# A change to a kernel

A Trainium2 kernel in Tile for eight cores. Each change is traced through the code before it is run; then its result is given, and at the end why.

## The inputs

From the reference program:

~~~python
kernel_name = 'mk_prb_d2_jaxref_r4_605626'
~~~

The reference program's inputs, by name, type and shape, before any split over the cores:

~~~text
L0_attn_x: bfloat16 [2, 2048, 256]
L0_attn_Wq: bfloat16 [256, 256]
L0_attn_bq: bfloat16 [256]
L0_attn_Wk: bfloat16 [256, 256]
L0_attn_bk: bfloat16 [256]
L0_attn_Wv: bfloat16 [256, 256]
L0_attn_bv: bfloat16 [256]
L0_attn_Wo: bfloat16 [256, 256]
L0_attn_bo: bfloat16 [256]
L0_ffn_router_w: bfloat16 [8, 256]
L0_ffn_w1: bfloat16 [8, 256, 512]
L0_ffn_w2: bfloat16 [8, 512, 256]
L1_attn_Wq: bfloat16 [256, 256]
L1_attn_bq: bfloat16 [256]
L1_attn_Wk: bfloat16 [256, 256]
L1_attn_bk: bfloat16 [256]
L1_attn_Wv: bfloat16 [256, 256]
L1_attn_bv: bfloat16 [256]
L1_attn_Wo: bfloat16 [256, 256]
L1_attn_bo: bfloat16 [256]
L1_ffn_Wg: bfloat16 [8, 256]
L1_ffn_W1: bfloat16 [8, 512, 256]
L1_ffn_W2: bfloat16 [8, 256, 512]
L1_ffn_W3: bfloat16 [8, 512, 256]
~~~

## The kernel

This version passes the check below.

~~~python
import numpy as np
import concourse.bass as bass
import concourse.tile as tile
from concourse import mybir
from concourse.libnrt import PhysicalAddress, get_dma_mask_from_physical, logical_to_physical_core_id
from concourse.kernels.custom_comms.mesh import (
    tile_mesh_allgather_device,
    tile_mesh_alltoall_device,
)
F32, F16, BF16 = mybir.dt.float32, mybir.dt.float16, mybir.dt.bfloat16
ALU, ACT, AX = mybir.AluOpType, mybir.ActivationFunctionType, mybir.AxisListType
ALL8 = ("core_a", "core_b", "hbm")
GROUPS = [list(range(8))]
NE, NT, CAP, KSEL = 8, 4, 64, 512
ROUNDS = 7
EPS = 1e-5
def input_shard_spec():
    return {
        "L0_attn_x": ("core_a", ("core_b", "hbm"), None),
        "L1_ffn_W1": (ALL8, None, None),
        "L1_ffn_W2": (ALL8, None, None),
        "L1_ffn_W3": (ALL8, None, None),
    }
def _consts():
    p = np.arange(128)
    blk = (p[:, None] // 16 == np.arange(8)[None, :]).astype(np.float64)
    g = (p // 2) % 8
    hot = (g[:, None] == np.arange(8)[None, :]).astype(np.float64)
    hot = np.concatenate([hot, np.ones((128, 1))], 1)
    r = 2.0 * 9.0 ** -(np.arange(ROUNDS) + 1)
    offs = np.concatenate([(g[:, None] + 1) * r[None, :], np.zeros((128, 1))], 1)
    doff = offs[:, 1:] - offs[:, :-1]
    step = np.tile(np.repeat(r, 9), (128, 1))
    c32 = np.concatenate([blk, hot, offs, doff, step], 1).astype(np.float32)
    freq = 1.0 / 10000.0 ** np.array([0.0, 2.0])
    pos = (np.arange(8)[:, None, None] % 4) * 512 + np.arange(4)[None, None, :] * 128 + p[None, :, None]
    ang = pos[..., None] * freq
    batch = (np.arange(8)[:, None] // 4 == np.arange(8)[None, :] // 4).astype(np.float64)
    batch = np.broadcast_to(batch[:, None, :], (8, 128, 8))
    own = np.broadcast_to(np.eye(8)[:, None, :], (8, 128, 8))
    percore = np.concatenate(
        [np.cos(ang).reshape(8, 128, 8), np.sin(ang).reshape(8, 128, 8), batch, own], 2
    ).astype(np.float32)
    return c32, percore
def kernel(tc, ins, outs):
    nc = tc.nc
    out = outs[0]
    v, s, g, t, sy = nc.vector, nc.scalar, nc.gpsimd, nc.tensor, nc.sync
    c32_np, percore_np = _consts()
    c32_d = nc.inline_tensor(c32_np, name="c32_tab")
    pc_d = nc.inline_tensor(percore_np, name="percore_tab")
    from contextlib import ExitStack
    with ExitStack() as st:
        pool = lambda name, bufs, **k: st.enter_context(tc.tile_pool(name=name, bufs=bufs, **k))
        cst = pool("cst", 1)
        wts = pool("wts", 1)
        act = pool("act", 1)
        rot = pool("rot", 3)
        sm = pool("sm", 2)
        psA = pool("psA", 2, space=bass.MemoryType.PSUM)
        psR = pool("psR", 2, space=bass.MemoryType.PSUM)
        psB = pool("psB", 2, space=bass.MemoryType.PSUM)
        psC = pool("psC", 2, space=bass.MemoryType.PSUM)
        def T(p, shape, dt, name, **k):
            return p.tile(shape, dt, name=name, **k)
        def after(inst, prev):
            tc.add_manual_dep(inst.ins, prev.ins.name, mybir.DependencyInfo(mybir.DependencyClass.NoSync, mybir.DependencyReason.DATA))
            return inst
        def preload(func, prev=None):
            inst = s.preload_act_table(func)
            if prev is not None:
                after(inst, prev)
            return inst
        rsh = lambda a, p=128: a.rearrange("(k p) n -> p k n", p=p)
        x = T(act, [128, NT, 256], BF16, "x")
        xv = ins["L0_attn_x"][0].rearrange("(i p) d -> p i d", p=128)
        sy.dma_start(out=x[:, 0:2], in_=xv[:, 0:2])
        s.dma_start(out=x[:, 2:4], in_=xv[:, 2:4])
        preload(ACT.Exp)
        rw = T(cst, [16, 256], BF16, "rw")
        s.dma_start(out=rw[0:8, :], in_=ins["L0_ffn_router_w"][:, :])
        s.dma_start(out=rw[8:16, :], in_=ins["L1_ffn_Wg"][:, :])
        wqkv = T(wts, [128, 2, 768], BF16, "wqkv")
        for j, n in enumerate(["Wq", "Wk", "Wv"]):
            sy.dma_start(out=wqkv[:, :, j * 256 : j * 256 + 256], in_=rsh(ins["L0_attn_" + n][:, :]))
        bqkv = T(wts, [128, 768], BF16, "bqkv")
        for j, n in enumerate(["bq", "bk", "bv"]):
            sy.dma_start(out=bqkv[:, j * 256 : j * 256 + 256], in_=ins["L0_attn_" + n][:].partition_broadcast(128))
        c32 = T(cst, [128, 18 + 11 * ROUNDS], F32, "c32")
        blk, hot9 = c32[:, 0:8], c32[:, 8:17]
        offs = c32[:, 17 : 18 + ROUNDS]
        doff = c32[:, 18 + ROUNDS : 18 + 2 * ROUNDS]
        stepc = c32[:, 18 + 2 * ROUNDS : 18 + 11 * ROUNDS]
        w1s = T(wts, [128, NE, 2, 512], BF16, "w1s")
        w2s = T(wts, [128, NE, 4, 256], BF16, "w2s")
        n13 = T(wts, [128, 2, 4, 256], BF16, "n13")
        n2 = T(wts, [128, 2, 512], BF16, "n2")
        def load_expert(e):
            sy.dma_start(out=w1s[:, e], in_=rsh(ins["L0_ffn_w1"][e]))
            sy.dma_start(out=w2s[:, e], in_=rsh(ins["L0_ffn_w2"][e]))
        load_expert(0)
        pc = T(cst, [128, 32], F32, "pc")
        pid = sy.partition_id()
        sy.dma_start(out=pc[:], in_=pc_d[bass.ds(pid, 1), :, :].squeeze(0))
        sy.dma_start(out=c32[:], in_=c32_d[:, :])
        sy.dma_start(out=n13[:, 0], in_=rsh(ins["L1_ffn_W1"][0]))
        sy.dma_start(out=n13[:, 1], in_=rsh(ins["L1_ffn_W3"][0]))
        sy.dma_start(out=n2[:], in_=rsh(ins["L1_ffn_W2"][0]))
        load_expert(1)
        bo2 = T(wts, [128, 2, 256], BF16, "bo2")
        sy.dma_start(out=bo2[:, 0, :], in_=ins["L0_attn_bo"][:].partition_broadcast(128))
        sy.dma_start(out=bo2[:, 1, :], in_=ins["L1_attn_bo"][:].partition_broadcast(128))
        for e in range(2, NE):
            load_expert(e)
        wo = T(wts, [128, 2, 2, 256], BF16, "wo")
        sy.dma_start(out=wo[:, 0], in_=rsh(ins["L0_attn_Wo"][:, :]))
        sy.dma_start(out=wo[:, 1], in_=rsh(ins["L1_attn_Wo"][:, :]))
        wqkv1 = T(wts, [128, 2, 768], BF16, "wqkv1")
        for j, n in enumerate(["Wq", "Wk", "Wv"]):
            sy.dma_start(out=wqkv1[:, :, j * 256 : j * 256 + 256], in_=rsh(ins["L1_attn_" + n][:, :]))
        b1r = T(wts, [6, 128], BF16, "b1r")
        for j, n in enumerate(["bq", "bk", "bv"]):
            sy.dma_start(out=b1r[2 * j : 2 * j + 2, :], in_=ins["L1_attn_" + n][:].rearrange("(k p) -> k p", p=128))
        onesb = T(cst, [128, 128], BF16, "onesb")
        identb = T(cst, [128, 128], BF16, "identb")
        onest = T(cst, [128, 128], F16, "onest")
        identt = T(cst, [128, 128], F16, "identt")
        trit = T(cst, [128, 128], F16, "trit")
        onesft = T(cst, [128, 128], F32, "onesft")
        identft = T(cst, [128, 128], F32, "identft")
        iott = T(cst, [128, CAP], F16, "iott")
        def diag(o, i, op=ALU.is_equal):
            g.affine_select(out=o[:], in_=i[:], pattern=[[1, 128]], compare_op=op, fill=0.0, base=0, channel_multiplier=-1)
        g.memset(onesb[:], 1.0)
        diag(identb, onesb)
        nhalf = T(cst, [128, NT], F32, "nhalf")
        g.memset(nhalf[:], -0.5)
        g.memset(onest[:], 1.0)
        diag(identt, onest)
        diag(trit, onest, ALU.is_gt)
        g.iota(iott[:], pattern=[[1, CAP]], base=0, channel_multiplier=0, allow_small_or_imprecise_dtypes=True)
        z512 = T(cst, [128, 128], F32, "z512")
        def late_constants():
            g.memset(onesft[:], 1.0)
            diag(identft, onesft)
            g.memset(z512[:], 1.0 / 512)
            g.memset(phalf[:], 0.5)
            g.tensor_copy(out=hotc[:], in_=hot9)
        hotc = T(cst, [128, 9], F16, "hotc")
        ident, tri, ones, iota, identf, onesf = identt[:], trit[:], onest[:], iott[:], identft[:], onesft[:]
        def ln_stats(src):
            stats = T(sm, [128, 6], F32, "stats", bufs=4)
            v.bn_stats(out=stats[:], in_=src)
            return stats
        def ln_aggr(mv, i, stats):
            v.bn_aggr(out=mv[:, i, :], in_=stats[:])
        def ln_root(mv, rstd, i0, n):
            rs = rstd[:, i0 : i0 + n]
            v.tensor_scalar(out=rs, in0=mv[:, i0 : i0 + n, 1], scalar1=EPS, scalar2=None, op0=ALU.add)
            g.tensor_tensor(out=rs, in0=rs, in1=nhalf[:, 0:n], op=ALU.pow)
        def ln_bias(mv, rstd, i, n=1):
            nb = T(sm, [128, n], F32, "nb")
            v.scalar_tensor_tensor(out=nb[:], in0=mv[:, i : i + n, 0], scalar=-1.0, in1=rstd[:, i : i + n], op0=ALU.mult, op1=ALU.mult)
            return nb
        def ln_act(src, dst, nb, rstd, i, j=0):
            s.activation(out=dst[:, i, :], in_=src, func=ACT.Identity, scale=rstd[:, i : i + 1], bias=nb[:, j : j + 1])
        def ln_apply(src, dst, mv, rstd, i, eng):
            eng.tensor_scalar(out=dst[:, i, :], in0=src, scalar1=mv[:, i, 0:1], scalar2=rstd[:, i : i + 1], op0=ALU.subtract, op1=ALU.mult)
        def warm(n):
            pw = T(psC, [128, 4, 128], F32, "pw", tag="c")
            for _ in range(n):
                t.matmul(pw[:], lhsT=onesb[:], rhs=onesb[:].unsqueeze(1).to_broadcast([128, 4, 128]), start=True, stop=True)
        def transpose_pair(dst, src, i0, idn, dt, eng):
            pp = T(psC, [128, 2, 256], dt, "pp", tag="c")
            for ii in range(2):
                for k in range(2):
                    t.transpose(pp[:, k, ii * 128 : ii * 128 + 128], src[:, i0 + ii, k * 128 : k * 128 + 128], idn)
            return eng(dst[:, :, i0 * 128 : i0 * 128 + 256], pp[:])
        vcopy = lambda o, i: v.tensor_copy(out=o, in_=i)
        scopy = lambda o, i: s.copy(out=o, in_=i)
        wrg = T(cst, [128, 2, 16], BF16, "wrg")
        xT = T(act, [128, 2, 512], BF16, "xT", tag="xT")
        xn = T(act, [128, NT, 256], F16, "xn")
        xnT = T(act, [128, 2, 512], F16, "xnT")
        mv0 = T(act, [128, NT, 2], F32, "mv0")
        rstd0 = T(act, [128, NT], F32, "rstd0")
        qkv = T(act, [128, NT, 768], F16, "qkv", tag="qkv")
        qT = T(act, [128, 2, 512], F16, "qT")
        mine = T(wts, [128, 3, 1024], BF16, "mine")
        share13 = T(wts, [128, 8, 2, 1024], BF16, "share13")
        share2 = T(wts, [128, 8, 1024], BF16, "share2")
        mm = T(act, [128, 2, 256], BF16, "mm")
        kva = T(act, [128, 8, 32], F32, "kva")
        bo1 = T(wts, [128, 256], F32, "bo1")
        bqk1 = T(cst, [128, 4], F32, "bqk1")
        wgrep = T(cst, [128, 2, 2, 8, 8, 2], BF16, "wgrep")
        steps = T(act, [128, ROUNDS, 9], F32, "steps")
        th = T(act, [128, ROUNDS + 1], F32, "th")
        doffr = T(act, [128, ROUNDS], F32, "doffr")
        phalf = T(cst, [128, 1], F32, "phalf")
        mk0 = T(act, [128, NT, 8], F16, "mk0")
        wr = T(act, [128, NT, 8], F32, "wr")
        f2 = lambda a: a.rearrange("p i e -> p (i e)")
        xg0 = T(act, [128, 2, 8, NT, CAP], F16, "xg0", tag="xg")
        ysc0 = T(act, [128, 4, NT, 256], F16, "ysc0", tag="ysc")
        def new_slots():
            P = T(act, [128, NT, 8, CAP], F16, "P")
            Pw = T(act, [128, NT, 8, CAP], F16, "Pw")
            PT = T(act, [128, NT, 4, 128], F16, "PT")
            return P, Pw, PT
        def positions(mk, windowed, meanwhile=lambda: None):
            pp = T(psC, [128, NT, 8], F32, "ppos", tag="c")
            t.matmul(f2(pp[:]), lhsT=tri, rhs=f2(mk[:]), start=True, stop=not windowed)
            if windowed:
                t.matmul(pp[:, 1::2, :], lhsT=ones, rhs=mk[:, 0::2, :], start=False, stop=True)
            pos = T(act, [128, NT, 8], F16, "pos")
            pos0 = T(sm, [128, NT, 8], F32, "pos0")
            v.tensor_scalar(out=pos0[:], in0=mk[:], scalar1=-1.0, scalar2=1024.0, op0=ALU.add, op1=ALU.mult)
            meanwhile()
            v.tensor_tensor(out=pos[:], in0=pp[:], in1=pos0[:], op=ALU.add)
            return pos
        def onehot(P, pos, i0, n, eng):
            eng.tensor_tensor(out=P[:, i0 : i0 + n], in0=iota.unsqueeze(1).unsqueeze(1).to_broadcast([128, n, 8, CAP]), in1=pos[:, i0 : i0 + n].unsqueeze(3).to_broadcast([128, n, 8, CAP]), op=ALU.is_equal)
        def weighted(Pw, P, w, i0, n, eng):
            eng.tensor_tensor(out=Pw[:, i0 : i0 + n], in0=P[:, i0 : i0 + n], in1=w[:, i0 : i0 + n].unsqueeze(3).to_broadcast([128, n, 8, CAP]), op=ALU.mult)
        def slots_t(PT, Pw, i0):
            pt_ = T(psC, [128, 2, 4, 128], F16, "ppt1", tag="c")
            for ii in range(2):
                for q in range(4):
                    t.transpose(pt_[:, ii, q, :], Pw[:, i0 + ii, 2 * q : 2 * q + 2, :].rearrange("p e c -> p (e c)"), ident)
            scopy(PT[:, i0 : i0 + 2], pt_[:])
        def rope(i):
            qk4 = qkv[:, i, 0:512].rearrange("p (h j) -> p h j", j=16)[:, :, 0:4].rearrange("p h (a b) -> p h a b", b=2)
            re, im = qk4[:, :, :, 0], qk4[:, :, :, 1]
            co = pc[:, 2 * i : 2 * i + 2].unsqueeze(1).to_broadcast([128, 32, 2])
            si = pc[:, 8 + 2 * i : 10 + 2 * i].unsqueeze(1).to_broadcast([128, 32, 2])
            a1, a2 = (T(sm, [128, 32, 2], F32, n) for n in ("ra1", "ra2"))
            b1, b2 = (T(sm, [128, 32, 2], F32, n) for n in ("rb1", "rb2"))
            g.tensor_tensor(out=a1[:], in0=re, in1=co, op=ALU.mult)
            g.tensor_tensor(out=a2[:], in0=im, in1=si, op=ALU.mult)
            g.tensor_tensor(out=b1[:], in0=re, in1=si, op=ALU.mult)
            g.tensor_tensor(out=b2[:], in0=im, in1=co, op=ALU.mult)
            g.tensor_tensor(out=re, in0=a1[:], in1=a2[:], op=ALU.subtract)
            g.tensor_tensor(out=im, in0=b1[:], in1=b2[:], op=ALU.add)
        def project0(i, on_act=False):
            pq = T(psB, [128, 512], F32, "pq", tag="b")
            pv = T(psC, [128, 256], F32, "pv", tag="c")
            for po_, c0, c1 in ((pq, 0, 512), (pv, 512, 768)):
                if on_act:
                    t.matmul(po_[:], lhsT=onesb[0:1, :], rhs=bqkv[0:1, c0:c1], start=True, stop=False)
                for k in range(2):
                    t.matmul(po_[:], lhsT=xnT[:, k, i * 128 : i * 128 + 128], rhs=wqkv[:, k, c0:c1], start=(k == 0 and not on_act), stop=(k == 1))
            def finish():
                for po_, c0, c1 in ((pq, 0, 512), (pv, 512, 768)):
                    if on_act:
                        scopy(qkv[:, i, c0:c1], po_[:])
                    else:
                        v.tensor_tensor(out=qkv[:, i, c0:c1], in0=po_[:], in1=bqkv[:, c0:c1], op=ALU.add)
                rope(i)
            return finish
        def router_logits():
            lgp = T(psC, [128, NT + 1, 8], F32, "lgp", tag="c")
            for k in range(2):
                t.matmul(lgp[:, NT, :], lhsT=onesb[:], rhs=wrg[:, k, 0:8], start=(k == 0), stop=(k == 1))
            for i in range(NT):
                for k in range(2):
                    t.matmul(lgp[:, i, :], lhsT=xT[:, k, i * 128 : i * 128 + 128], rhs=wrg[:, k, 0:8], start=(k == 0), stop=(k == 1))
            lg = T(act, [128, NT, 8], F32, "lg")
            top = T(act, [128, NT, 8], F32, "top")
            wsums = T(sm, [128, 8], F32, "wsums")
            mws = T(sm, [128, NT, 8], F32, "mws")
            v.tensor_copy(out=wsums[:], in_=lgp[:, NT, :])
            v.tensor_tensor(out=mws[:], in0=wsums[:].unsqueeze(1).to_broadcast([128, NT, 8]), in1=mv0[:, :, 0:1].to_broadcast([128, NT, 8]), op=ALU.mult)
            v.tensor_tensor(out=lg[:], in0=lgp[:, 0:NT, :], in1=mws[:], op=ALU.subtract)
            for i in range(NT):
                v.max(out=top[:, i, :], in_=lg[:, i, :])
            v.tensor_tensor(out=mk0[:], in0=lg[:], in1=top[:, :, 1:2].to_broadcast([128, NT, 8]), op=ALU.is_ge)
            return lg, top
        def router_exp(lg, top):
            g.tensor_tensor(out=lg[:], in0=lg[:], in1=top[:, :, 0:1].to_broadcast([128, NT, 8]), op=ALU.subtract)
            g.tensor_tensor(out=lg[:], in0=lg[:], in1=rstd0[:].unsqueeze(2).to_broadcast([128, NT, 8]), op=ALU.mult)
            s.activation(out=lg[:], in_=lg[:], func=ACT.Exp)
        def router_weights(lg):
            v.tensor_tensor(out=lg[:], in0=lg[:], in1=mk0[:], op=ALU.mult)
            den = T(sm, [128, NT], F32, "den")
            v.reduce_sum(out=den[:], in_=lg[:], axis=AX.X)
            v.reciprocal(out=den[:], in_=den[:])
            v.tensor_scalar(out=den[:], in0=den[:], scalar1=64.0, scalar2=None, op0=ALU.mult)
            v.tensor_tensor(out=wr[:], in0=lg[:], in1=den[:].unsqueeze(2).to_broadcast([128, NT, 8]), op=ALU.mult)
        def kv_product():
            kvp = T(psC, [128, 2, 128], F32, "kvp", tag="c")
            for h in range(2):
                for i in range(NT):
                    t.matmul(kvp[:, h, :], lhsT=qkv[:, i, 512 + h * 128 : 640 + h * 128], rhs=qkv[:, i, 256 + h * 128 : 384 + h * 128], start=(i == 0), stop=(i == NT - 1))
            kvm = T(sm, [128, 2, 8, 16], F32, "kvm")
            for h in range(2):
                v.tensor_tensor(out=kvm[:, h], in0=kvp[:, h, :].rearrange("p (b j) -> p b j", j=16), in1=blk.unsqueeze(2).to_broadcast([128, 8, 16]), op=ALU.mult)
            kvc = T(act, [128, 2, 16], F32, "kvc")
            v.reduce_sum(out=kvc[:], in_=kvm[:].rearrange("p h b j -> p h j b"), axis=AX.X)
            tile_mesh_allgather_device(tc, kva[:], kvc[:].rearrange("p h j -> p (h j)"), "R p f -> S p R f", replica_groups=GROUPS)
        def own_expert(j):
            pp = T(psB, [128, 1024], BF16, "ppw", tag="b")
            if j < 2:
                for k in range(2):
                    for a in range(4):
                        t.transpose(pp[:, k * 512 + a * 128 : k * 512 + a * 128 + 128], n13[:, j, a, k * 128 : k * 128 + 128], identb[:])
            else:
                for k in range(4):
                    for a in range(2):
                        t.transpose(pp[:, k * 256 + a * 128 : k * 256 + a * 128 + 128], n2[:, a, k * 128 : k * 128 + 128], identb[:])
            s.copy(out=mine[:, j, :], in_=pp[:])
        def share_up():
            tile_mesh_allgather_device(tc, share13[:].rearrange("p r j f -> p r (j f)"), mine[:, 0:2].rearrange("p j f -> p (j f)"), "R p f -> S p R f", replica_groups=GROUPS, stream="w")
        def share_down():
            tile_mesh_allgather_device(tc, share2[:], mine[:, 2], "R p f -> S p R f", replica_groups=GROUPS, stream="v")
        bvt = T(cst, [128, 2], BF16, "bvt")
        sq = T(sm, [128, 2, 8], F32, "sq")
        nw = T(sm, [128, 1], F32, "nw")
        def layer1_biases():
            ptb = T(psC, [128, 6], BF16, "ptb", tag="c")
            t.transpose(ptb[:], b1r[:], identb[:6, :6])
            v.tensor_copy(out=bqk1[:], in_=ptb[:, 0:4])
            v.tensor_copy(out=bvt[:], in_=ptb[:, 4:6])
        def gate_weights():
            g.tensor_tensor(out=sq[:], in0=wrg[:, :, 8:16], in1=wrg[:, :, 8:16], op=ALU.mult)
            g.memset(wgrep[:], 0.0)
            for k in range(2):
                for hv in range(2):
                    g.tensor_copy(out=wgrep[:, k, hv, :, :, hv], in_=wrg[:, k, 8:16].unsqueeze(2).to_broadcast([128, 8, 8]))
        def layer1_prep():
            pbo = T(psC, [128, 256], F32, "pbo", tag="c")
            for h in range(2):
                t.matmul(pbo[:], lhsT=bvt[:, h : h + 1].to_broadcast([128, 128]), rhs=wo[:, 1, h, :], start=(h == 0), stop=(h == 1))
            v.tensor_tensor(out=bo1[:], in0=pbo[:], in1=bo2[:, 1, :], op=ALU.add)
            pnw = T(psC, [128, 8], F32, "pnw", tag="c")
            for k in range(2):
                t.matmul(pnw[:], lhsT=onesf, rhs=sq[:, k, :], start=(k == 0), stop=(k == 1))
            nw8 = T(sm, [128, 8], F32, "nw8")
            v.scalar_tensor_tensor(out=nw8[:], in0=pnw[:], scalar=16.2 * 16.2, in1=pc[:, 24:32], op0=ALU.mult, op1=ALU.mult, accum_out=nw[:])
            g.tensor_tensor(out=nw[:], in0=nw[:], in1=phalf[:], op=ALU.pow)
        def search_grid():
            v.tensor_scalar(out=steps[:].rearrange("p r q -> p (r q)"), in0=stepc, scalar1=nw[:, 0:1], scalar2=None, op0=ALU.mult)
            v.tensor_scalar(out=doffr[:], in0=doff, scalar1=nw[:, 0:1], scalar2=None, op0=ALU.mult)
            v.tensor_scalar(out=th[:, 0:1], in0=offs[:, 0:1], scalar1=-1.0, scalar2=nw[:, 0:1], op0=ALU.add, op1=ALU.mult)
        kvbd = T(sm, [128, 2, 8, 16], BF16, "kvbd")
        def kv_matrix():
            g.tensor_tensor(out=kva[:], in0=kva[:], in1=pc[:, 16:24].unsqueeze(2).to_broadcast([128, 8, 32]), op=ALU.mult)
            kvs = T(sm, [128, 2, 16], F32, "kvs")
            v.reduce_sum(out=kvs[:], in_=kva[:].rearrange("p r (h j) -> p h j r", h=2), axis=AX.X)
            for h in range(2):
                g.tensor_tensor(out=kvbd[:, h], in0=kvs[:, h, :].unsqueeze(1).to_broadcast([128, 8, 16]), in1=blk.unsqueeze(2).to_broadcast([128, 8, 16]), op=ALU.mult)
        def kv_out():
            pm = T(psC, [128, 2, 256], F32, "pm", tag="c")
            for h in range(2):
                t.matmul(pm[:, h, :], lhsT=kvbd[:, h].rearrange("p b j -> p (b j)"), rhs=wo[:, 0, h, :], start=True, stop=True)
            s.activation(out=mm[:], in_=pm[:], func=ACT.Copy, scale=0.25)
        def gather0(i):
            for k in range(2):
                pg = T((psA, psR)[k], [128, 8, CAP], F32, "pg", tag="ar"[k])
                t.matmul(pg[:].rearrange("p e c -> p (e c)"), lhsT=xn[:, i, k * 128 : k * 128 + 128], rhs=P0[:, i].rearrange("p e c -> p (e c)"), start=True, stop=True)
                (vcopy if (k, i) in ((0, 2), (1, 2)) else scopy)(xg0[:, k, :, i, :], pg[:])
        def up0(e):
            h0 = T(rot, [128, 4, NT * CAP], F16, "h0", bufs=4)
            for m2 in range(2):
                ph = T((psA, psR)[m2], [128, 2, NT * CAP], F32, "ph", tag="ar"[m2])
                for mi in range(2):
                    m = m2 * 2 + mi
                    for k in range(2):
                        t.matmul(ph[:, mi, :], lhsT=w1s[:, e, k, m * 128 : m * 128 + 128], rhs=xg0[:, k, e].rearrange("p i c -> p (i c)"), start=(k == 0), stop=(k == 1))
                r = T(rot, [128, 2, NT * CAP], F16, "r")
                s.activation(out=r[:], in_=ph[:], func=ACT.Relu, scale=0.125)
                v.tensor_tensor(out=h0[:, m2 * 2 : m2 * 2 + 2, :], in0=r[:], in1=r[:], op=ALU.mult)
            return h0
        def down0(q, hs, evac=(scopy, vcopy)):
            for i2 in range(2):
                py = T(psB, [128, 2, 256], F32, "py", tag="b")
                for ii in range(2):
                    i = i2 * 2 + ii
                    for m in range(4):
                        for ee in range(2):
                            last = t.matmul(py[ee * 64 : ee * 64 + 64, ii, :], lhsT=hs[ee][:, m, i * CAP : i * CAP + CAP], rhs=w2s[:, 2 * q + ee, m, :], start=(m == 0), stop=(m == 3))
                evac[i2](ysc0[:, q, i2 * 2 : i2 * 2 + 2, :], py[:])
            return last
        ET = mybir.EngineType
        ordered = {ET.PE, ET.DVE, ET.Activation, ET.Pool}
        with tc.manual_schedule(engines=ordered):
            warm(4)
            st = [ln_stats(x[:, 0, :]), ln_stats(x[:, 1, :])]
            transpose_pair(xT, x, 0, identb[:], BF16, scopy)
            ln_aggr(mv0, 0, st[0])
            ln_aggr(mv0, 1, st[1])
            st += [ln_stats(x[:, 2, :]), ln_stats(x[:, 3, :])]
            transpose_pair(xT, x, 2, identb[:], BF16, scopy)
            warm(1)
            pt = T(psB, [128, 2, 16], BF16, "pt", tag="b")
            for k in range(2):
                t.transpose(pt[:, k, :], rw[:, k * 128 : k * 128 + 128], identb[:16, :16])
            ln_aggr(mv0, 2, st[2])
            ln_aggr(mv0, 3, st[3])
            ln_root(mv0, rstd0, 0, 4)
            v.tensor_copy(out=wrg[:], in_=pt[:])
            warm(1)
            nb = ln_bias(mv0, rstd0, 0, 4)
            lg, top = router_logits()
            for i in (0, 1, 3):
                ln_act(x[:, i, :], xn, nb, rstd0, i, i)
            warm(2)
            transpose_pair(xnT, xn, 0, ident, F16, scopy)
            pos = positions(mk0, False, lambda: ln_apply(x[:, 2, :], xn, mv0, rstd0, 2, v))
            warm(1)
            P0, Pw0, PT0 = new_slots()
            onehot(P0, pos, 0, 1, v)
            transpose_pair(xnT, xn, 2, ident, F16, scopy)
            onehot(P0, pos, 1, 1, v)
            gather0(0)
            onehot(P0, pos, 2, 1, v)
            gather0(1)
            fp = [project0(0, True)]
            onehot(P0, pos, 3, 1, v)
            gather0(2)
            gather0(3)
            fp[0]()
            router_exp(lg, top)
            fp.append(project0(1))
            fp[1]()
            hs = [up0(0)]
            fp.append(project0(2))
            fp[2]()
            hs.append(up0(1))
            fp.append(project0(3, True))
            fp[3]()
            nxt = [up0(2)]
            down0(0, hs)
            router_weights(lg)
            weighted(Pw0, P0, wr, 0, 2, g)
            own_expert(0)
            nxt.append(up0(3))
            hs = nxt
            kv_product()
            late_constants()
            own_expert(1)
            share_up()
            weighted(Pw0, P0, wr, 2, 2, g)
            nxt = [up0(4)]
            down0(1, hs)
            slots_t(PT0, Pw0, 0)
            nxt.append(up0(5))
            hs = nxt
            kv_matrix()
            gate_weights()
            for i0 in (0, 2):
                transpose_pair(qT, qkv, i0, ident, F16, scopy)
            layer1_biases()
            nxt = [up0(6)]
            slots_t(PT0, Pw0, 2)
            layer1_prep()
            search_grid()
            down0(2, hs)
            kv_out()
            nxt.append(up0(7))
            resb = [T(psR, [128, 2, 256], F32, "res%d" % j, tag="r") for j in range(2)]
            res = lambda i: resb[i // 2][:, i % 2, :]
            for j in range(2):
                t.matmul(resb[j][:], lhsT=identb[:], rhs=x[:, 2 * j : 2 * j + 2, :], start=True, stop=True)
                t.matmul(resb[j][:], lhsT=onesb[0:1, :], rhs=bo2[0:1, 0, :].unsqueeze(1).to_broadcast([1, 2, 256]), start=False, stop=True, skip_group_check=True)
            for i in range(NT):
                for h in range(2):
                    t.matmul(res(i), lhsT=qT[:, h, i * 128 : i * 128 + 128], rhs=mm[:, h, :], start=False, stop=True, skip_group_check=True)
                for q in range(3):
                    t.matmul(res(i), lhsT=PT0[:, i, q, :], rhs=ysc0[:, q, i, :], start=False, stop=True, skip_group_check=True)
            down0(3, nxt, (scopy, scopy))
            for i in range(NT):
                t.matmul(res(i), lhsT=PT0[:, i, 3, :], rhs=ysc0[:, 3, i, :], start=False, stop=True, skip_group_check=True)
            own_expert(2)
            warm(4)
        xn1 = T(act, [128, NT, 256], F16, "xn1")
        x1T = T(act, [128, 2, 512], F16, "x1T", tag="xT")
        mv1 = T(act, [128, NT, 2], F32, "mv1")
        rstd1 = T(act, [128, NT], F32, "rstd1")
        sct = T(act, [128, NT, 8], F32, "sct")
        scs = T(act, [128, 256], F32, "scs")
        sce = T(act, [128, 256], F32, "sce")
        q1T = T(act, [128, 2, 512], F16, "q1T")
        k1T = T(act, [128, 2, 512], F16, "k1T")
        v1 = T(act, [128, NT, 8, 33], F16, "v1")
        prob = T(wts, [128, 4, NT, 2, 64], F16, "prob", tag="w2s")
        PTp = T(act, [128, 4, NT, 2, 64], F16, "PTp", tag="qkv")
        nmx = T(act, [128, 4, NT, 2], F32, "nmx")
        ssb = T(act, [128, 4, NT, 2, 64], F32, "ssb")
        sc8 = 32.0 ** -0.5
        psl = {}
        def project(j, h, on_act):
            pq = T((psA, psB)[h], [128, 512], F32, "pq1", tag="ab"[h])
            for k in range(2):
                t.matmul(pq[:], lhsT=wqkv1[:, k, j * 256 + h * 128 : j * 256 + h * 128 + 128], rhs=x1T[:, k, :], start=(k == 0), stop=(k == 1))
            dst, bias = (q1T, k1T)[j], bqk1[:, j * 2 + h : j * 2 + h + 1]
            if on_act:
                s.activation(out=dst[:, h, :], in_=pq[:], func=ACT.Identity, bias=bias)
            else:
                v.tensor_scalar(out=dst[:, h, :], in0=pq[:], scalar1=bias, scalar2=None, op0=ALU.add)
        def project_v(i2):
            pv = T(psB, [128, 2, 256], F32, "pv1", tag="b")
            for ii in range(2):
                i = i2 * 2 + ii
                for k in range(2):
                    t.matmul(pv[:, ii, :], lhsT=x1T[:, k, i * 128 : i * 128 + 128], rhs=wqkv1[:, k, 512:768], start=(k == 0), stop=(k == 1))
            scopy(v1[:, i2 * 2 : i2 * 2 + 2, :, 0:32], pv[:].rearrange("p i (h d) -> p i h d", d=32))
        def scores(rg):
            ps = psl[rg] = T((psA, psB)[rg // 2], [128, NT, 2, 64], F32, "ps", tag="ab"[rg // 2])
            for i in range(NT):
                for hh in range(2):
                    for b in range(2):
                        tok = slice(i * 128 + b * 64, i * 128 + b * 64 + 64)
                        t.matmul(ps[b * 64 : b * 64 + 64, i, hh, :], lhsT=q1T[rg * 32 : rg * 32 + 32, hh, tok], rhs=k1T[rg * 32 : rg * 32 + 32, hh, tok], start=True, stop=True)
        def row_max(rg, half):
            ii = slice(half * 2, half * 2 + 2)
            v.tensor_reduce(out=nmx[:, rg, ii], in_=ssb[:, rg, ii], axis=AX.X, op=ALU.max)
            g.tensor_tensor(out=ssb[:, rg, ii], in0=ssb[:, rg, ii], in1=nmx[:, rg, ii].unsqueeze(3).to_broadcast([128, 2, 2, 64]), op=ALU.subtract)
        def exps(rg):
            s.activation(out=prob[:, rg], in_=ssb[:, rg], func=ACT.Exp, scale=sc8)
        def prob_t(rg):
            ppt = T(psA, [128, NT, 2, 64], F16, "ppt", tag="a")
            for i in range(NT):
                for hh in range(2):
                    for b in range(2):
                        pr = slice(b * 64, b * 64 + 64)
                        t.transpose(ppt[pr, i, hh, :], prob[pr, rg, i, hh, :], identt[pr, pr])
            return lambda eng: eng(PTp[:, rg], ppt[:])
        nmax = T(sm, [128, 2], F32, "nmax")
        ex = T(act, [128, 256], F32, "ex")
        junk = T(act, [128, 256], F32, "junk")
        thr = T(act, [128, 8, 1], F32, "thr")
        tl = T(act, [128, 8, 2], F32, "tl")
        oN = T(act, [128, NT, 256], F16, "oN")
        aT = T(act, [128, 2, 512], F16, "aT")
        mx2 = T(sm, [1, 1], F32, "mx2")
        mm2 = T(sm, [128, 1], F32, "mm2")
        z1 = T(sm, [128, 1], F32, "z1")
        def count(rd):
            c1 = T(sm, [128, 1], F16, "c1")
            v.tensor_scalar(out=junk[:], in0=sce[:], scalar1=th[:, rd : rd + 1], scalar2=32.0, op0=ALU.is_ge, op1=ALU.add, accum_out=c1[:])
            pcnt = T(psC, [128, 9], F32, "pcnt", tag="c")
            t.matmul(pcnt[:], lhsT=c1[:].to_broadcast([128, 128]), rhs=hotc[:], start=True, stop=True)
            v.tensor_tensor(out=steps[:, rd, 8:9], in0=th[:, rd : rd + 1], in1=doffr[:, rd : rd + 1], op=ALU.add)
            return pcnt
        def narrow(rd, pcnt):
            j9 = T(sm, [128, 9], F32, "j9")
            v.scalar_tensor_tensor(out=j9[:], in0=pcnt[:], scalar=float(KSEL + 512), in1=steps[:, rd, :], op0=ALU.is_ge, op1=ALU.mult, accum_out=th[:, rd + 1 : rd + 2])
        def attn_heads(i):
            po = T(psC, [128, 8, 33], F32, "po", tag="c")
            for hh in range(2):
                for rg in range(4):
                    h = hh * 4 + rg
                    for b in range(2):
                        pr = slice(b * 64, b * 64 + 64)
                        t.matmul(po[pr, h, :], lhsT=PTp[pr, rg, i, hh, :], rhs=v1[pr, i, h, :], start=True, stop=True)
            def finish():
                rz = T(sm, [128, 8], F32, "rz")
                v.reciprocal(out=rz[:], in_=po[:, :, 32])
                v.tensor_tensor(out=oN[:, i, :].rearrange("p (h d) -> p h d", d=32), in0=po[:, :, 0:32], in1=rz[:].unsqueeze(2).to_broadcast([128, 8, 32]), op=ALU.mult)
            return finish
        def attn_out(i):
            for h in range(2):
                t.matmul(res(i), lhsT=aT[:, h, i * 128 : i * 128 + 128], rhs=wo[:, 1, h, :], start=False, stop=True, skip_group_check=True)
        mk = T(act, [128, NT, 8], F16, "mk")
        wt = T(act, [128, NT, 8], F32, "wt")
        xg = T(act, [128, 2, 2, 8, CAP], F16, "xg1", tag="xg")
        ysc = T(act, [128, 2, 4, 256], F16, "ysc1", tag="ysc")
        fin = T(act, [128, NT, 256], BF16, "fin")
        every = T(wts, [128, 8, NT, 256], BF16, "every", tag="w1s")
        def gather(w):
            for k in range(2):
                pg = T((psA, psB)[k], [128, 8 * CAP], F32, "pg", tag="ab"[k])
                for i in (2 * w, 2 * w + 1):
                    t.matmul(pg[:], lhsT=xn1[:, i, k * 128 : k * 128 + 128], rhs=P[:, i].rearrange("p e c -> p (e c)"), start=(i == 2 * w), stop=(i == 2 * w + 1))
                (scopy if k else vcopy)(xg[:, w, k].rearrange("p e c -> p (e c)"), pg[:])
        def pair_up(w, q):
            pab = []
            for j in range(2):
                pa = T((psA, psB)[j], [128, 2, 4, CAP], F32, "pf%d" % j, tag="ab"[j])
                for ee in range(2):
                    e = 2 * q + ee
                    for m in range(4):
                        for k in range(2):
                            t.matmul(pa[:, ee, m, :], lhsT=share13[:, e, j, k * 512 + m * 128 : k * 512 + m * 128 + 128], rhs=xg[:, w, k, e, :], start=(k == 0), stop=(k == 1))
                pab.append(pa)
            sl = T(rot, [128, 2, 4, CAP], F32, "sl", bufs=2)
            s.activation(out=sl[:], in_=pab[0][:], func=ACT.Silu)
            h1 = T(rot, [128, 2, 4, CAP], F16, "h1")
            v.scalar_tensor_tensor(out=h1[:], in0=sl[:], scalar=1.0 / 64, in1=pab[1][:], op0=ALU.mult, op1=ALU.mult)
            return h1
        def pair_down(w, q, h1):
            py = T(psC, [128, 256], F32, "py1", tag="c")
            for k in range(4):
                for ee in range(2):
                    t.matmul(py[ee * 64 : ee * 64 + 64, :], lhsT=h1[:, ee, k, :], rhs=share2[:, 2 * q + ee, k * 256 : k * 256 + 256], start=(k == 0), stop=(k == 3))
            scopy(ysc[:, w, q, :], py[:])
        def scatter(i, q):
            t.matmul(res(i), lhsT=PT[:, i, q, :], rhs=ysc[:, i // 2, q, :], start=False, stop=True, skip_group_check=True)
        with tc.manual_schedule(engines=ordered):
            def store(i):
                v.tensor_tensor(out=fin[:, i, :], in0=res(i), in1=bo1[:], op=ALU.add)
            psr = T(psC, [128, 256], F32, "psr", tag="c")
            def gate(hv):
                for k in range(2):
                    t.matmul(psr[:], lhsT=wgrep[:, k, hv].rearrange("p e g h -> p (e g h)"), rhs=x1T[:, k, hv * 256 : hv * 256 + 256], start=(hv + k == 0), stop=(hv + k == 2))
            st = [ln_stats(res(i)) for i in (0, 1)]
            for i in (0, 1):
                ln_aggr(mv1, i, st[i])
            ln_root(mv1, rstd1, 0, 2)
            st += [ln_stats(res(i)) for i in (2, 3)]
            for i in (2, 3):
                ln_aggr(mv1, i, st[i])
            ln_root(mv1, rstd1, 2, 2)
            nb = ln_bias(mv1, rstd1, 0, 2)
            for i in (0, 1):
                ln_act(res(i), xn1, nb, rstd1, i, i)
            transpose_pair(x1T, xn1, 0, ident, F16, scopy)
            for i in (2, 3):
                ln_apply(res(i), xn1, mv1, rstd1, i, v)
            warm(1)
            transpose_pair(x1T, xn1, 2, ident, F16, vcopy)
            gate(0)
            gate(1)
            v.tensor_copy(out=scs[:], in_=psr[:])
            tile_mesh_alltoall_device(tc, sce[:], scs[:], "R (S q) t -> S (R q) t", {"q": 16}, replica_groups=GROUPS)
            share_down()
            project(1, 0, False)
            project(0, 0, True)
            g.memset(v1[:, :, :, 32:33], 1.0)
            project(0, 1, True)
            project(1, 1, True)
            pst = T(psC, [128, NT, 8], F32, "pst", tag="c")
            for i in range(NT):
                for k in range(2):
                    t.matmul(pst[:, i, :], lhsT=x1T[:, k, i * 128 : i * 128 + 128], rhs=wrg[:, k, 8:16], start=(k == 0), stop=(k == 1))
            scopy(sct[:], pst[:])
            def collect(rg):
                scores(rg)
                scopy(ssb[:, rg], psl[rg][:])
            rounds = count(0)
            v.tensor_reduce(out=mm2[:], in_=sce[:], axis=AX.X, op=ALU.max)
            collect(0)
            narrow(0, rounds)
            evac = {}
            for rd in range(1, ROUNDS):
                rounds = count(rd)
                if rd == 1:
                    row_max(0, 0)
                    collect(1)
                    pmx = T(psC, [1, 128], F32, "pmx", tag="c")
                    t.transpose(pmx[:], mm2[:], identf)
                if rd == 2:
                    row_max(0, 1)
                    collect(2)
                    exps(0)
                    v.tensor_reduce(out=mx2[:], in_=pmx[:], axis=AX.X, op=ALU.max)
                    project_v(0)
                if rd == 3:
                    row_max(1, 0)
                    collect(3)
                    pbc = T(psC, [128, 1], F32, "pbc", tag="c")
                    t.matmul(pbc[:], lhsT=onesf[0:1, :], rhs=mx2[:], start=True, stop=True)
                    row_max(1, 1)
                    evac[0] = prob_t(0)
                    project_v(1)
                if rd == 4:
                    v.tensor_scalar(out=nmax[:, 0:1], in0=pbc[:], scalar1=-1.0, scalar2=None, op0=ALU.mult)
                    row_max(2, 0)
                    exps(1)
                    evac[0](scopy)
                    row_max(2, 1)
                    evac[1] = prob_t(1)
                if rd == 5:
                    row_max(3, 0)
                    exps(2)
                    evac[1](scopy)
                    s.activation(out=ex[:], in_=sce[:], func=ACT.Exp, bias=nmax[:, 0:1])
                    evac[2] = prob_t(2)
                    row_max(3, 1)
                if rd == 6:
                    exps(3)
                    evac[2](scopy)
                    evac[3] = prob_t(3)
                    evac[3](scopy)
                narrow(rd, rounds)
            lo = th[:, ROUNDS : ROUNDS + 1]
            tile_mesh_allgather_device(tc, thr[:], lo, "R p f -> S p R f", replica_groups=GROUPS)
            v.scalar_tensor_tensor(out=junk[:], in0=sce[:], scalar=lo, in1=ex[:], op0=ALU.is_ge, op1=ALU.mult, accum_out=z1[:])
            pz = T(psC, [128, 1], F32, "pz", tag="c")
            t.matmul(pz[:], lhsT=z512[:], rhs=z1[:], start=True, stop=True)
            heads = [attn_heads(0)]
            v.reciprocal(out=nmax[:, 1:2], in_=pz[:])
            tile_mesh_allgather_device(tc, tl[:], nmax[:], "R p f -> S p R f", replica_groups=GROUPS, stream="t")
            heads.append(attn_heads(1))
            for f in heads:
                f()
            warm(1)
            v.tensor_tensor(out=mk[:], in0=sct[:], in1=thr[:, :, 0].unsqueeze(1).to_broadcast([128, NT, 8]), op=ALU.is_ge)
            pos = positions(mk, True)
            transpose_pair(aT, oN, 0, ident, F16, scopy)
            warm(2)
            P, Pw, PT = new_slots()
            onehot(P, pos, 0, 1, v)
            onehot(P, pos, 1, 1, v)
            bc = lambda j: tl[:, :, j].unsqueeze(1).to_broadcast([128, NT, 8])
            g.tensor_tensor(out=wt[:], in0=sct[:], in1=bc(0), op=ALU.add)
            g.tensor_scalar(out=wt[:], in0=wt[:], scalar1=0.0, scalar2=None, op0=ALU.min)
            wexp = s.activation(out=wt[:], in_=wt[:], func=ACT.Exp)
            preload(ACT.Silu, wexp)
            gather(0)
            g.tensor_tensor(out=wt[:], in0=wt[:], in1=bc(1), op=ALU.mult)
            weighted(Pw, P, wt, 0, 2, g)
            warm(1)
            onehot(P, pos, 2, 1, v)
            h1 = pair_up(0, 0)
            onehot(P, pos, 3, 1, v)
            weighted(Pw, P, wt, 2, 2, g)
            work = [(w, q) for w in range(2) for q in range(4)]
            for n, (w, q) in enumerate(work):
                nxt = pair_up(*work[n + 1]) if n + 1 < len(work) else None
                if n == 0:
                    attn_heads(2)()
                if n == 1:
                    attn_heads(3)()
                    gather(1)
                if n == 2:
                    slots_t(PT, Pw, 0)
                if n == 3:
                    transpose_pair(aT, oN, 2, ident, F16, scopy)
                    for i in (0, 1):
                        attn_out(i)
                if n == 4:
                    for i in (0, 1):
                        for k in range(4):
                            scatter(i, k)
                    for i in (0, 1):
                        store(i)
                if n == 5:
                    slots_t(PT, Pw, 2)
                if n == 6:
                    for i in (2, 3):
                        attn_out(i)
                if n == 7:
                    for i in (2, 3):
                        for k in range(3):
                            scatter(i, k)
                pair_down(w, q, h1)
                h1 = nxt
            for i in (2, 3):
                scatter(i, 3)
            for i in (2, 3):
                store(i)
        ov = out.rearrange("b (c i p) d -> p (b c) i d", p=128, i=NT)
        eng = [mybir.EngineType.Pool, mybir.EngineType.SP]
        pieces = [(0, 2), (2, 3), (3, 4)]
        with tc.collective(replica_groups=GROUPS, shared_outs=[every[:]], sems=len(pieces)) as cc:
            for arm in tc.SwitchCoreId(eng, n=256):
                rank = arm.logical % 8
                ph8 = [logical_to_physical_core_id(arm.logical - rank + r, arm.node_id_4, trn_type="TRN2") for r in range(8)]
                masks = [get_dma_mask_from_physical(src_phys=ph8[r], dst_phys=ph8[0]) for r in range(8)]
                if rank:
                    pa_ = PhysicalAddress.from_phys(ph8[0])
                    for j, (a, c) in enumerate(pieces):
                        cc.remote_dma(every[:, rank, a:c, :], fin[:, a:c, :], remote_sem=cc.sems[j], dma_engine_mask=masks[rank], pid=pa_.pnc, routing_id=pa_.rid)
                else:
                    cc.wait_entry_barrier(synchronizes=[every[:]])
                    total = sum(bin(m).count("1") for m in masks[1:])
                    for j, (a, c) in enumerate(pieces):
                        cc.wait_inc(cc.sems[j], total, acquire=[every[:, :, a:c, :]])
                    for j, (a, c) in enumerate(pieces):
                        sy.dma_start(out=ov[:, 0, a:c], in_=fin[:, a:c, :])
                        for i in range(a, c):
                            sy.dma_start(out=ov[:, 1:8, i], in_=every[:, 1:8, i])
~~~

## The check

Each version is built for the chip and then run in the instruction-level simulator with its race detector on. The run must end, and the outputs must be finite and agree with the reference within bounds. A version can fail by a data race, a semaphore race, a deadlock, NaN or inf, wrong values, a read of memory that it has not written, or a refusal by the build. The simulator fills memory that was never written with NaN and refuses most reads of bytes that still belong to an earlier tile. Tile gives a tile its slot at its first write; tiles of one tag take their slots in the order in which the code first writes them, while other ready work may be reordered; a deadlock over slots is found when the kernel is built.

## Change 1, to the kernel above

~~~diff
--- before.py
+++ after.py
@@ -229,6 +229,30 @@
                 for q in range(4):
                     t.transpose(pt_[:, ii, q, :], Pw[:, i0 + ii, 2 * q : 2 * q + 2, :].rearrange("p e c -> p (e c)"), ident)
             scopy(PT[:, i0 : i0 + 2], pt_[:])
+        ov = T(act, [128, 2, NT, 8], F32, "ov")
+        ovi = T(cst, [1, 2], mybir.dt.int32, "ovi")
+        def overflow(layer, pos):
+            cnt = T(sm, [128, 1], F16, "cnt")
+            v.tensor_scalar(out=ov[:, layer], in0=pos[:], scalar1=float(CAP), scalar2=0.0, op0=ALU.is_ge, op1=ALU.add, accum_out=cnt[:])
+            pn = T(psC, [1, 1], F32, "pn", tag="c")
+            t.matmul(pn[:], lhsT=cnt[:], rhs=onest[:, 0:1], start=True, stop=True)
+            return pn
+        def overflow_flag(layer, pn):
+            v.tensor_copy(out=ovi[:, layer : layer + 1], in_=pn[:])
+        def overflowed(layer):
+            return nc.values_load(ovi[:, layer : layer + 1], engines=[ET.PE, ET.Activation, ET.DVE], min_val=0, max_val=128 * NT * 8)
+        def dense(layer, up, down):
+            for e in range(NE):
+                hd = T(act, [128, 4, 512], F16, "hd", tag="ssb")
+                for m in range(4):
+                    up(e, m, hd[:, m, :])
+                for i in range(NT):
+                    pd = T(psC, [128, 256], F32, "pd", tag="c")
+                    for m in range(4):
+                        t.matmul(pd[:], lhsT=hd[:, m, i * 128 : i * 128 + 128], rhs=down(e, m), start=(m == 0), stop=(m == 3))
+                    yd = T(rot, [128, 256], F32, "yd", tag="h0", bufs=4)
+                    v.tensor_scalar(out=yd[:], in0=pd[:], scalar1=ov[:, layer, i, e : e + 1], scalar2=None, op0=ALU.mult)
+                    t.matmul(res(i), lhsT=identf, rhs=yd[:], start=False, stop=True, skip_group_check=True)
         def rope(i):
             qk4 = qkv[:, i, 0:512].rearrange("p (h j) -> p h j", j=16)[:, :, 0:4].rearrange("p h (a b) -> p h a b", b=2)
             re, im = qk4[:, :, :, 0], qk4[:, :, :, 1]
@@ -432,6 +456,8 @@
             nxt = [up0(2)]
             down0(0, hs)
             router_weights(lg)
+            overflow_flag(0, overflow(0, pos))
+            g.tensor_tensor(out=ov[:, 0], in0=ov[:, 0], in1=wr[:], op=ALU.mult)
             weighted(Pw0, P0, wr, 0, 2, g)
             own_expert(0)
             nxt.append(up0(3))
@@ -472,6 +498,16 @@
             for i in range(NT):
                 t.matmul(res(i), lhsT=PT0[:, i, 3, :], rhs=ysc0[:, 3, i, :], start=False, stop=True, skip_group_check=True)
             own_expert(2)
+            with tc.If(overflowed(0) > 0):
+                def up(e, m, hd):
+                    pu = T(psB, [128, 512], F32, "pu", tag="b")
+                    for k in range(2):
+                        t.matmul(pu[:], lhsT=w1s[:, e, k, m * 128 : m * 128 + 128], rhs=xnT[:, k, :], start=(k == 0), stop=(k == 1))
+                    r = T(rot, [128, 2, NT * CAP], F16, "r")
+                    rf = r[:].rearrange("p a b -> p (a b)")
+                    s.activation(out=rf, in_=pu[:], func=ACT.Relu, scale=0.125)
+                    v.tensor_tensor(out=hd, in0=rf, in1=rf, op=ALU.mult)
+                dense(0, up, lambda e, m: w2s[:, e, m, :])
             warm(4)
         xn1 = T(act, [128, NT, 256], F16, "xn1")
         x1T = T(act, [128, 2, 512], F16, "x1T", tag="xT")
@@ -700,6 +736,7 @@
             pos = positions(mk, True)
             transpose_pair(aT, oN, 0, ident, F16, scopy)
             warm(2)
+            overflow_flag(1, overflow(1, pos))
             P, Pw, PT = new_slots()
             onehot(P, pos, 0, 1, v)
             onehot(P, pos, 1, 1, v)
@@ -710,9 +747,22 @@
             preload(ACT.Silu, wexp)
             gather(0)
             g.tensor_tensor(out=wt[:], in0=wt[:], in1=bc(1), op=ALU.mult)
+            g.tensor_tensor(out=ov[:, 1], in0=ov[:, 1], in1=wt[:], op=ALU.mult)
             weighted(Pw, P, wt, 0, 2, g)
             warm(1)
             onehot(P, pos, 2, 1, v)
+            with tc.If(overflowed(1) > 0):
+                def up(e, m, hd):
+                    pu = []
+                    for j in range(2):
+                        pu.append(T((psA, psB)[j], [128, 512], F32, "pu%d" % j, tag="ab"[j]))
+                        for k in range(2):
+                            t.matmul(pu[j][:], lhsT=share13[:, e, j, k * 512 + m * 128 : k * 512 + m * 128 + 128], rhs=x1T[:, k, :], start=(k == 0), stop=(k == 1))
+                    sl = T(rot, [128, 2, 4, CAP], F32, "sl", bufs=2)
+                    sf = sl[:].rearrange("p a b c -> p (a b c)")
+                    s.activation(out=sf, in_=pu[0][:], func=ACT.Silu)
+                    v.scalar_tensor_tensor(out=hd, in0=sf, scalar=1.0 / 64, in1=pu[1][:], op0=ALU.mult, op1=ALU.mult)
+                dense(1, up, lambda e, m: share2[:, e, m * 256 : m * 256 + 256])
             h1 = pair_up(0, 0)
             onehot(P, pos, 3, 1, v)
             weighted(Pw, P, wt, 2, 2, g)
~~~

### Trace

1. The diff, in order.
 - Helpers: `ov` [128,2,4,8] F32 in `act` (256 B), `ovi` [1,2] int32 in `cst`, `cnt` [128,1] F16 in `sm`, `pn` [1,1] in psC tag `c`, and `overflow`, `overflow_flag`, `overflowed`, `dense`. `dense` uses `hd` on tag `ssb`, `pd` on psC `c`, `yd` on rot tag `h0`, and accumulates into `res(i)`.
 - Layer 0: a flag and a Pool multiply of `ov[:, 0]` by `wr` after `router_weights`.
 - Layer 0: a `tc.If` after `own_expert(2)`, with `pu` on psB `b` and `r` on rot.
 - Layer 1: a flag after `warm(2)`, then a Pool multiply by `wt`.
 - Layer 1: a `tc.If` before `pair_up(0, 0)`, with `pu0`/`pu1` on psA/psB and `sl` on rot.

2. Names. `overflowed` uses `ET`, bound at `ET = mybir.EngineType` before any call. `dense` uses `res` and `identf`; `res` is bound by `res = lambda i: ...` above the first If. Does the later `ov = out.rearrange(...)` break the closures? It rebinds the same cell, but only after both manual-schedule blocks have called every helper. Closed.

3. The count. `positions` gives `pp + (mk-1)*1024`. A chosen token holds its rank, at most 127 in layer 0 and 255 in layer 1. An unchosen token holds at most -769. So `is_ge 64` marks exactly the ranks that match no iota column in `onehot`. What does `op1=ALU.add, scalar2=0.0` mean beside `accum_out`? In `count`, 16 partitions with `scalar2=32.0` make up the 512 in `float(KSEL + 512)`, so `scalar2` seeds the sum once per partition. Here the seed is 0 and the sum is at most 32, exact in F16. An F16 `accum_out` is also what `c1` uses. `ov` stays 0 or 1 before weighting under either reading, since adding 0.0 changes nothing.

4. The flag matmul. `lhsT=cnt` [128,1] and `rhs=onest[:, 0:1]` are both F16, giving [1,1] F32 in PSUM. `onest` is memset before the first schedule. VectorE reads PSUM and writes int32 to SBUF. The maximum is 128*32 = 4096, equal to `max_val`. Two columns of `ovi` are written separately and each is read only after its own write. `nc.values_load` names PE, Activation and DVE, the three engines the bodies use. The waits are generated from the tile accesses.

5. Order around layer 0's flag. PE runs `down0(0, hs)`, then the `pn` matmul. DVE runs the vcopy evacuation of `down0`, `router_weights`, the `ov` compare, then the copy of `pn`. PE waits for `cnt`, and DVE then waits for `pn`; nothing earlier on DVE needs `pn`. Could psC be full? Tag `c` has two slots, and earlier `pv` tiles are evacuated by each `fp[i]()`. No cycle. Pool then multiplies `ov[:, 0]` by `wr`, which DVE wrote earlier; neither operand is in PSUM.

6. Layer 0 body, if taken. `up` computes w1 times `xnT`: [128,128]^T by [128,512] for k = 0,1, one bank. `xnT` holds the same normalised values that `gather0` takes from `xn`. `r` is [128,2,256], flattened to 512, matching `hd[:, m, :]`. The result is relu(z/8) squared, and `wr` carries 64, as in the sparse path. `w1s` and `w2s` are still theirs: `every` and `prob`, sharing those tags, are first written in layer 1.

7. Slots there. `hd` is 4*512*2 = 4096 B in the 8192 B `ssb` slot, and one buffer serves e = 0, 1, ..., 7. Expert 1's first write waits for expert 0's 16 down matmuls, all earlier in PE order. In layer 0 the `ssb` tile is not yet written. In layer 1 its last reader, `exps(3)`, precedes the If. `yd` is 1024 B in 2048 B `h0` slots, 4 deep; the last `h0` reader is `down0(3, ...)`, before the If. Every `yd` is freed by the next PE matmul. Closed.

8. Does the accumulation land in `res`? `resb[j]` opens with `start=True` over a full bank, 2*256 fp32. The Trainium skill's PSUM page says a matmul without `first_mm` adds where the bit is set, and nothing else starts a group in those two psR banks afterwards. `lhsT=identf, rhs=yd` are both F32, the pairing already legal in `pnw`. `identf` is made in `late_constants()`, ahead of either If. In layer 0 the addition precedes `ln_stats(res(i))`.

9. Layer 1 body. `x1T` took tag `xT` and nothing takes it after. `share13` and `share2` use the indexing of `pair_up` and `pair_down`. `sl` flattens to 2*4*64 = 512. The `scalar_tensor_tensor` has one PSUM tensor input, `pu[1]`, so the one-PSUM-input rule holds. psA and psB slots were freed by `gather(0)`'s copies. `ov[:, 1]` is multiplied by finished `wt`, including `bc(1)`, before the If. No tile held open across the If needs a slot used inside: tag `c`'s `po` and `pp` tiles are evacuated, and `pair_up(0, 0)` comes after.

10. Space, padded to 32 B. `act` sums to 75424, `wts` 106240, `cst` 5216, `rot` 18432, `sm` 6976: 212288 B. The SBUF page gives 224-16, about 208 KiB, leaving about 550. The change adds `ov` 256, `ovi` 32, `cnt` 2*32 = 64, in all 352, giving 212640. It fits by about 200 B; `hd`, `yd`, `r` and `sl` add nothing. PSUM stays at four pools of two banks. Whether the mesh helpers hold SBUF is in lines left out; the verdict cannot rest on that.

11. Untaken branch. Capacity 64 in layer 0 meets a mean of 128*2/8 = 32 per block and expert. Layer 1 selects 512 of 4096, so a 256-token window has a mean of 32. The passing code drops overflow and agrees with the reference, so both flags are probably zero and the bodies skipped. Then `res` is unchanged and results equal the earlier version's. Waits that skipped bodies would have made are the builder's to balance; the lines doing that are left out. Activation tables: Relu is in every set and Silu was preloaded before the second If.

12. Weighing. No ordering, shape, dtype or lifetime fault follows from the printed lines. The riskiest new access is `hd` in the `ssb` slot across both layers, closed by `exps(3)` preceding the second If and by no `ssb` write before the first. The remaining doubts are the margin of about 200 B and the handling of `tc.If` inside a manual schedule. The forecast is a pass.

Verdict before the run: it passes the check (chance of passing: 64 in 100).

### Result

The version passed the check.

## Why change 1 passed

A near version deadlocked:

~~~text
concourse.bass_interp.DeadlockException: Deadlock detected!
Tile yd_2200 (needed by I-2157, BassTileConditionalBlock from kernel.py::772) is waiting for a slot of tag 'h1' of pool 'rot' (bufs=3); only 2 of that tag's slots are held (by h1_2085, h1_2143), but this control-flow block can't start until as many are free as its body uses.
If the tiles on a line above must be live at the same time, raise bufs= for their tag or give some of them another tag.
Core 0, ins I-2710, InstMatmult from kernel.py::635 deadlocked waiting for instruction I-2685, InstMatmult from kernel.py::255 to start in instruction I-2710
[cut]
~~~

From that version to this one (the hunks that bear on the fault; one other is left out):

~~~diff
--- before.py
+++ after.py
@@ -251,5 +251,5 @@
                     for m in range(4):
                         t.matmul(pd[:], lhsT=hd[:, m, i * 128 : i * 128 + 128], rhs=down(e, m), start=(m == 0), stop=(m == 3))
-                    yd = T(rot, [128, 256], F32, "yd", tag="h1")
+                    yd = T(rot, [128, 256], F32, "yd", tag="h0", bufs=4)
                     v.tensor_scalar(out=yd[:], in0=pd[:], scalar1=ov[:, layer, i, e : e + 1], scalar2=None, op0=ALU.mult)
                     t.matmul(res(i), lhsT=identf, rhs=yd[:], start=False, stop=True, skip_group_check=True)
@@ -747,12 +748,23 @@
             gather(0)
             g.tensor_tensor(out=wt[:], in0=wt[:], in1=bc(1), op=ALU.mult)
+            g.tensor_tensor(out=ov[:, 1], in0=ov[:, 1], in1=wt[:], op=ALU.mult)
             weighted(Pw, P, wt, 0, 2, g)
             warm(1)
             onehot(P, pos, 2, 1, v)
+            with tc.If(overflowed(1) > 0):
+                def up(e, m, hd):
+                    pu = []
+                    for j in range(2):
+                        pu.append(T((psA, psB)[j], [128, 512], F32, "pu%d" % j, tag="ab"[j]))
+                        for k in range(2):
+                            t.matmul(pu[j][:], lhsT=share13[:, e, j, k * 512 + m * 128 : k * 512 + m * 128 + 128], rhs=x1T[:, k, :], start=(k == 0), stop=(k == 1))
+                    sl = T(rot, [128, 2, 4, CAP], F32, "sl", bufs=2)
+                    sf = sl[:].rearrange("p a b c -> p (a b c)")
+                    s.activation(out=sf, in_=pu[0][:], func=ACT.Silu)
+                    v.scalar_tensor_tensor(out=hd, in0=sf, scalar=1.0 / 64, in1=pu[1][:], op0=ALU.mult, op1=ALU.mult)
+                dense(1, up, lambda e, m: share2[:, e, m * 256 : m * 256 + 256])
             h1 = pair_up(0, 0)
             onehot(P, pos, 3, 1, v)
             weighted(Pw, P, wt, 2, 2, g)
-            overflow_flag(1, overflow(1, pos))
-            g.tensor_tensor(out=ov[:, 1], in0=ov[:, 1], in1=wt[:], op=ALU.mult)
             work = [(w, q) for w in range(2) for q in range(4)]
             for n, (w, q) in enumerate(work):
@@ -770,16 +782,4 @@
                         attn_out(i)
                 if n == 4:
-                    with tc.If(overflowed(1) > 0):
-                        def up(e, m, hd):
-                            pu = []
-                            for j in range(2):
-                                pu.append(T((psA, psB)[j], [128, 512], F32, "pu%d" % j, tag="ab"[j]))
-                                for k in range(2):
-                                    t.matmul(pu[j][:], lhsT=share13[:, e, j, k * 512 + m * 128 : k * 512 + m * 128 + 128], rhs=x1T[:, k, :], start=(k == 0), stop=(k == 1))
-                            sl = T(rot, [128, 2, 4, CAP], F32, "sl", bufs=2)
-                            sf = sl[:].rearrange("p a b c -> p (a b c)")
-                            s.activation(out=sf, in_=pu[0][:], func=ACT.Silu)
-                            v.scalar_tensor_tensor(out=hd, in0=sf, scalar=1.0 / 64, in1=pu[1][:], op0=ALU.mult, op1=ALU.mult)
-                        dense(1, up, lambda e, m: share2[:, e, m * 256 : m * 256 + 256])
                     for i in (0, 1):
                         for k in range(4):
~~~

The place most likely to break is the layer 1 `tc.If`. By the message's rule, a control-flow block starts only when as many slots of a tag are free as its body uses.

`dense` makes 8*4 = 32 `yd` tiles, one after another. In the near version they took tag `h1` (3 slots) from a block inside `if n == 4`. At that point `h1` for `work[4]` is live, and `nxt = pair_up(*work[n + 1])` has already made the one for `work[5]`. Both are read only by `pair_down` calls placed after the block, so one slot is free. The message names those holders, `h1_2085` and `h1_2143`. The body needs more than one slot, likely all three; the count is not printed.

Two edits remove this. `tag="h0", bufs=4` moves `yd` to slots whose last layer 0 reader is `down0(3, nxt, (scopy, scopy))`. Placing the block before `h1 = pair_up(0, 0)` means no `h1`, `sl` or `pf` tile is live across it. Either edit alone looks enough for this message; neither was run alone. The layer 0 block also follows every `h0` reader. The rule comes from the message, the lifetimes from the code.

On a chip. No chip run of this version is shown, and a pass in the simulator leaves that open.

The trace in hindsight. The forecast was right. Steps 7 and 9 decided it: the last `h0` reader precedes the If, and "`pair_up(0, 0)` comes after". Neither stated that a block claims its body's slots before it starts, and step 12 ranked `hd` above `yd`, the tile the near version hung on.

Step 6 puts the first write of `every` in layer 1; the code first uses `every` in the `tc.collective` block after that schedule, which is later still and harmless. The space sum recounts to 212288 B, plus 352, against about 212,800. The pass settles that the kernel fits and that `tc.If` builds inside the manual schedule. Step 11's "probably zero" is a guess about the flags; whether either body executed is not shown. The mesh helpers' space in step 10 rested on left-out lines.

To carry over. When a conditional block that allocates from rotating tags is added to a software-pipelined loop, list the tiles of each such tag that are live across the block and released only after it. If the body uses none of them, the block cannot start unless the remaining slots cover what its body uses, at most the tag's `bufs`.
